# A change to a kernel

A Trainium2 kernel in Tile. Each change is traced through the code before it is run; then its result is given, and at the end why.

## The reference

~~~python
import numpy as np
import jax
import jax.numpy as jnp
def _softmax(x, axis=-1):
    return jax.nn.softmax(x, axis=axis)
def _gelu(x):
    return jax.nn.gelu(x, approximate=True)
def _silu(x):
    return jax.nn.silu(x)
def _sigmoid(x):
    return jax.nn.sigmoid(x)
def _layernorm(x, axis=-1, eps=1e-5):
    m = jnp.mean(x, axis=axis, keepdims=True)
    v = jnp.var(x, axis=axis, keepdims=True)
    return (x - m) / jnp.sqrt(v + eps)
def _scatter_add(tgt, idx, src, axis=0):
    return tgt.at[idx].add(src)
def _segment_sum(src, seg, n):
    return jax.ops.segment_sum(src, seg, n)
kernel_name = 'mk_conv_preact_d2_conv_nchw256_d268d0'
def setup_inputs(seed: int = 0):
    np.random.seed(seed)
    _w = jnp.asarray
    def _rec_inputs():
        import jax
        import jax.numpy as jnp
        _gk = jax.random.key(seed)
        x = 7.22e-05 + 1 * jax.random.normal(jax.random.fold_in(_gk, 1), (32, 256, 32, 32), jnp.float32)
        return x
    x = _rec_inputs()
    def _L0_conv_setup():
        import jax, jax.numpy as jnp
        import numpy as np
        EXP_BITS = 5
        MAN_BITS = 10
        STRIDE = 1
        PAD = 1
        def float_quantize(x, exp_bits=EXP_BITS, man=MAN_BITS):
            emax = 2 ** (exp_bits - 1) - 1
            emin = 1 - emax
            ax = jnp.abs(x)
            e = jnp.floor(jnp.log2(jnp.where(ax > 0, ax, 1.0)))
            e = jnp.clip(e, emin, emax)
            scale = jnp.exp2(e - man)
            q = jnp.round(x / scale) * scale
            maxval = (2.0 - 2.0 ** (-man)) * 2.0 ** emax
            q = jnp.clip(q, -maxval, maxval)
            return jnp.where(ax > 0, q, jnp.zeros_like(x))
        def quant_gemm(a, b):
            return float_quantize(float_quantize(a) @ float_quantize(b))
        def _unfold(x, kh, kw):
            p = jax.lax.conv_general_dilated_patches(x, (kh, kw), (STRIDE, STRIDE), [(PAD, PAD), (PAD, PAD)])
            B, CK, Ho, Wo = p.shape
            a = p.reshape(B, CK, Ho * Wo).transpose(0, 2, 1)
            return (a, Ho, Wo)
        key = jax.random.key(seed)
        k1, k2, k3 = jax.random.split(key, 3)
        B, C, H, W = (32, 256, 32, 32)
        O, K = (256, 3)
        fan_in = C * K * K
        bound = 1.0 / np.sqrt(fan_in)
        x = jax.random.normal(k1, (B, C, H, W), dtype=jnp.float32)
        weight = jax.random.uniform(k2, (O, C, K, K), dtype=jnp.float32, minval=-bound, maxval=bound)
        bias = jax.random.uniform(k3, (O,), dtype=jnp.float32, minval=-bound, maxval=bound)
        return {'x': x, 'weight': weight, 'bias': bias}
    _L0_conv_all = _L0_conv_setup()
    _L0_conv_in = {k: v for k, v in _L0_conv_all.items() if k in ('weight', 'bias', )}
    del _L0_conv_all
    def _L1_conv_setup():
        import jax, jax.numpy as jnp
        import numpy as np
        K = 7
        PAD = 3
        G = 16
        GC = 16
        BN_EPS = 1e-05
        key = jax.random.key(seed)
        ks = jax.random.split(key, 6)
        C = 256
        Cr = C // 4
        O2 = K * K * G
        x = jax.random.normal(ks[0], (4, C, 56, 56), dtype=jnp.float32)
        w1 = jax.random.normal(ks[1], (Cr, C), dtype=jnp.float32) * (1.0 / np.sqrt(C))
        bn_gamma = jnp.ones((Cr,), dtype=jnp.float32)
        bn_beta = jnp.zeros((Cr,), dtype=jnp.float32)
        bn_mean = jax.random.normal(ks[2], (Cr,), dtype=jnp.float32) * 0.1
        bn_var = jax.random.uniform(ks[3], (Cr,), dtype=jnp.float32, minval=0.5, maxval=1.5)
        w2 = jax.random.normal(ks[4], (O2, Cr), dtype=jnp.float32) * (1.0 / np.sqrt(Cr))
        b2 = jnp.zeros((O2,), dtype=jnp.float32)
        return {'x': x, 'w1': w1, 'bn_gamma': bn_gamma, 'bn_beta': bn_beta, 'bn_mean': bn_mean, 'bn_var': bn_var, 'w2': w2, 'b2': b2}
    _L1_conv_all = _L1_conv_setup()
    _L1_conv_in = {k: v for k, v in _L1_conv_all.items() if k in ('w1', 'bn_gamma', 'bn_beta', 'bn_mean', 'bn_var', 'w2', 'b2', )}
    del _L1_conv_all
    return {
        "x": x,
        "L0_conv_weight": _L0_conv_in["weight"],
        "L0_conv_bias": _L0_conv_in["bias"],
        "L1_conv_w1": _L1_conv_in["w1"],
        "L1_conv_bn_gamma": _L1_conv_in["bn_gamma"],
        "L1_conv_bn_beta": _L1_conv_in["bn_beta"],
        "L1_conv_bn_mean": _L1_conv_in["bn_mean"],
        "L1_conv_bn_var": _L1_conv_in["bn_var"],
        "L1_conv_w2": _L1_conv_in["w2"],
        "L1_conv_b2": _L1_conv_in["b2"],
    }
def reference(x, L0_conv_weight, L0_conv_bias, L1_conv_w1, L1_conv_bn_gamma, L1_conv_bn_beta, L1_conv_bn_mean, L1_conv_bn_var, L1_conv_w2, L1_conv_b2):
    import jax
    import jax.numpy as jnp
    def _L0_conv_ref(x, weight, bias):
        import jax, jax.numpy as jnp
        import numpy as np
        EXP_BITS = 5
        MAN_BITS = 10
        STRIDE = 1
        PAD = 1
        def float_quantize(x, exp_bits=EXP_BITS, man=MAN_BITS):
            emax = 2 ** (exp_bits - 1) - 1
            emin = 1 - emax
            ax = jnp.abs(x)
            e = jnp.floor(jnp.log2(jnp.where(ax > 0, ax, 1.0)))
            e = jnp.clip(e, emin, emax)
            scale = jnp.exp2(e - man)
            q = jnp.round(x / scale) * scale
            maxval = (2.0 - 2.0 ** (-man)) * 2.0 ** emax
            q = jnp.clip(q, -maxval, maxval)
            return jnp.where(ax > 0, q, jnp.zeros_like(x))
        def quant_gemm(a, b):
            return float_quantize(float_quantize(a) @ float_quantize(b))
        def _unfold(x, kh, kw):
            p = jax.lax.conv_general_dilated_patches(x, (kh, kw), (STRIDE, STRIDE), [(PAD, PAD), (PAD, PAD)])
            B, CK, Ho, Wo = p.shape
            a = p.reshape(B, CK, Ho * Wo).transpose(0, 2, 1)
            return (a, Ho, Wo)
        B = x.shape[0]
        O, C, kh, kw = weight.shape
        a, Ho, Wo = _unfold(x, kh, kw)
        a2 = a.reshape(B * Ho * Wo, C * kh * kw)
        w2 = weight.reshape(O, -1)
        out = quant_gemm(a2, w2.T) + bias[None, :]
        out = out.reshape(B, Ho * Wo, O).transpose(0, 2, 1)
        return out.reshape(B, O, Ho, Wo)
    def _L1_conv_ref(x, w1, bn_gamma, bn_beta, bn_mean, bn_var, w2, b2):
        import jax, jax.numpy as jnp
        import numpy as np
        K = 7
        PAD = 3
        G = 16
        GC = 16
        BN_EPS = 1e-05
        b, C, H, W = x.shape
        y = jnp.einsum('oc,bchw->bohw', w1, x)
        scale = bn_gamma * jax.lax.rsqrt(bn_var + BN_EPS)
        y = jax.nn.relu(y * scale[None, :, None, None] + (bn_beta - bn_mean * scale)[None, :, None, None])
        w = jnp.einsum('oc,bchw->bohw', w2, y) + b2[None, :, None, None]
        w = w.reshape(b, G, K * K, H, W)
        xp = jnp.pad(x, ((0, 0), (0, 0), (PAD, PAD), (PAD, PAD)))
        patches = jnp.stack([xp[:, :, i:i + H, j:j + W] for i in range(K) for j in range(K)], axis=2)
        patches = patches.reshape(b, G, GC, K * K, H, W)
        out = jnp.einsum('bgkhw,bgckhw->bgchw', w, patches)
        return out.reshape(b, C, H, W)
    def _gn(v, G=32, eps=1e-5):
        B_, C_, H_, W_ = v.shape
        g = v.reshape(B_, G, C_ // G, H_, W_)
        m = jnp.mean(g, axis=(2, 3, 4), keepdims=True)
        s = jnp.var(g, axis=(2, 3, 4), keepdims=True)
        return ((g - m) / jnp.sqrt(s + eps)).reshape(v.shape)
    def _ln_c(v, eps=1e-6):
        m = jnp.mean(v, axis=1, keepdims=True)
        s = jnp.var(v, axis=1, keepdims=True)
        return (v - m) / jnp.sqrt(s + eps)
    def _ln_t(v, eps=1e-5):
        m = jnp.mean(v, axis=-1, keepdims=True)
        s = jnp.var(v, axis=-1, keepdims=True)
        return (v - m) / jnp.sqrt(s + eps)
    def _to_tokens(v):
        B_, C_, H_, W_ = v.shape
        return v.reshape(B_, C_, H_ * W_).transpose(0, 2, 1)
    def _from_tokens(t, like):
        B_, C_, H_, W_ = like.shape
        return t.transpose(0, 2, 1).reshape(B_, C_, H_, W_)
    x = x + _L0_conv_ref(_gn(x), L0_conv_weight, L0_conv_bias)
    x = x + _L1_conv_ref(_gn(x), L1_conv_w1, L1_conv_bn_gamma, L1_conv_bn_beta, L1_conv_bn_mean, L1_conv_bn_var, L1_conv_w2, L1_conv_b2)
    return x
~~~

## The kernel

This version passes the check below.

~~~python
from contextlib import ExitStack
import concourse.bass as bass
import concourse.tile as tile
from concourse import mybir
from concourse.masks import make_identity
from concourse._compat import with_exitstack
F16 = mybir.dt.float16
F32 = mybir.dt.float32
AF = mybir.ActivationFunctionType
ALU = mybir.AluOpType
P = 128
B, C, H, W = 32, 256, 32, 32
N = H * W
NT = 512
RT = NT // W
CH = C // P
K0, PAD0 = 3, 1
K1, PAD1 = 7, 3
TAPS = K1 * K1
CR = 64
G = 16
GC = C // G
GN = 8
GN_EPS = 1e-5
BN_EPS = 1e-5
F16_MAX = 65504.0
XR = 4
M = H // XR
JB = W // XR
WIN = XR + K1 - 1
WB = G * WIN
WPIX = WIN * WB
SW = K1 * G
S = H + 2 * PAD1
T = 4
TW = P // T
PAIR = 3 * GC
PAIRS = G // 2
BANKS = N // NT
WR = 4
WC = 8
NBAND = 3
NPIX = 5
FRONT = -52
LOAD = -56
LEAD = 12
@with_exitstack
def tile_quant_conv_then_involution(
    ctx: ExitStack,
    tc: tile.TileContext,
    x: bass.AP,
    w0: bass.AP,
    bias0: bass.AP,
    w1: bass.AP,
    bn_gamma: bass.AP,
    bn_beta: bass.AP,
    bn_mean: bass.AP,
    bn_var: bass.AP,
    w2: bass.AP,
    b2: bass.AP,
    out: bass.AP,
):
    nc = tc.nc
    PSUM = bass.MemoryType.PSUM
    const = ctx.enter_context(tc.tile_pool(name="const", bufs=1))
    xpool = ctx.enter_context(tc.tile_pool(name="xpool", bufs=5))
    small = ctx.enter_context(tc.tile_pool(name="small", bufs=2))
    work = ctx.enter_context(tc.tile_pool(name="work", bufs=2))
    dram = ctx.enter_context(tc.tile_pool(name="dram", bufs=1, space=bass.MemoryType.DRAM))
    ps_w = ctx.enter_context(tc.tile_pool(name="ps_w", bufs=1, space=PSUM))
    ps_acc = ctx.enter_context(tc.tile_pool(name="ps_acc", bufs=1, space=PSUM))
    ps_c = ctx.enter_context(tc.tile_pool(name="ps_c", bufs=1, space=PSUM))
    ps_m = ctx.enter_context(tc.tile_pool(name="ps_m", bufs=1, space=PSUM))
    def load_x(b):
        xt = xpool.tile([P, CH, N], F32, tag="x", name=f"x_{b}")
        for h in range(CH):
            nc.sync.dma_start(xt[:, h], x[b, h * P : (h + 1) * P])
        return xt
    def rsqrt(v, shape, tag):
        s = small.tile(shape, F32, tag=f"{tag}_s", name=f"{tag}_s")
        nc.scalar.activation(s, v, AF.Sqrt)
        r = small.tile(shape, F32, tag=f"{tag}_r", name=f"{tag}_r")
        nc.vector.reciprocal(r, s)
        t = small.tile(shape, F32, tag=f"{tag}_t", name=f"{tag}_t")
        nc.vector.tensor_mul(t, r, r)
        nc.vector.tensor_mul(t, t, v)
        nc.vector.tensor_scalar(t, t, -0.5, 1.5, ALU.mult, ALU.add)
        o = small.tile(shape, F32, tag=f"{tag}_o", name=f"{tag}_o")
        nc.vector.tensor_mul(o, r, t)
        return o
    x_tiles = {0: load_x(0)}
    avg = const.tile([P, P], F32, name="avg")
    nc.gpsimd.memset(avg, 1.0 / (GN * N))
    avg_g = avg.rearrange("p (g r) -> p g r", r=GN)
    for base, mult, step in ((0, 1, -GN), (GN - 1, -1, GN)):
        nc.gpsimd.affine_select(
            out=avg_g,
            in_=avg_g,
            compare_op=ALU.is_ge,
            fill=0.0,
            base=base,
            pattern=[[step, P // GN], [0, GN]],
            channel_multiplier=mult,
        )
    ident = const.tile([P, P], F32, name="ident")
    make_identity(nc, ident)
    xq = const.tile([P, CH, H, W], F16, name="xq")
    eps = const.tile([P, 1], F32, name="eps")
    nc.gpsimd.memset(eps, GN_EPS)
    three_halves = const.tile([P, 1], F32, name="three_halves")
    nc.gpsimd.memset(three_halves, 1.5)
    y_sb = [const.tile([P, N // 2], F32, name=f"y_{i}") for i in range(2)]
    bands = [const.tile([P, W, G, WIN], F32, name=f"band_{i}") for i in range(NBAND)]
    for t in bands[CH:]:
        nc.gpsimd.memset(t, 0.0)
    pixels = [const.tile([P, 2, PAIRS, PAIR], F32, name=f"pixels_{i}") for i in range(NPIX)]
    for t in pixels:
        nc.gpsimd.memset(t, 0.0)
    w_sb = const.tile([P, 2, S, G, WIN], F32, name="w_sb")
    nc.vector.memset(w_sb, 0.0)
    wd = dram.tile([H, S, K1 + PAD1, WB], F32, name="wd")
    acc = [ps_acc.tile([P, BANKS, W, H // BANKS], F32, name=f"acc_{h}") for h in range(CH)]
    wq = const.tile([P, CH, K0 * K0, C], F16, name="wq")
    for kh in range(CH):
        wf = bands[kh].rearrange("p j g r -> p (j g r)")[:, : K0 * K0 * C].rearrange("p (k c) -> p k c", c=C)
        nc.sync.dma_start(wf, w0[kh * P : (kh + 1) * P])
        nc.vector.tensor_scalar(wq[:, kh], wf, F16_MAX, -F16_MAX, ALU.min, ALU.max)
        nc.gpsimd.memset(bands[kh], 0.0)
    w2_sb = const.tile([P, K1, SW], F32, name="w2_sb")
    for i in range(2):
        nc.sync.dma_start(w2_sb[i * CR : (i + 1) * CR], w2)
    b2_sb = const.tile([P, 2, SW], F32, name="b2_sb")
    for dj in range(K1):
        t, e = divmod(dj, 2)
        nc.sync.dma_start(b2_sb[t * TW : (t + 1) * TW, e], b2[dj].partition_broadcast(TW))
    bias_sb = const.tile([P, CH], F32, name="bias_sb")
    nc.sync.dma_start(bias_sb, bias0.rearrange("(h p) -> p h", p=P))
    w1_sb = const.tile([P, CH, CR], F32, name="w1_sb")
    nc.sync.dma_start(w1_sb, w1.rearrange("(h p) o -> p h o", p=P))
    bn = const.tile([P, 4], F32, name="bn")
    for i, v in enumerate((bn_gamma, bn_beta, bn_mean, bn_var)):
        for r in range(2):
            nc.sync.dma_start(bn[r * CR : (r + 1) * CR, i : i + 1], v.unsqueeze(1))
    bn_ve = const.tile([P, 1], F32, name="bn_ve")
    nc.vector.tensor_scalar(bn_ve, bn[:, 3:4], BN_EPS, None, ALU.add)
    bn_r = rsqrt(bn_ve, [P, 1], "bn")
    bn_scale = const.tile([P, 1], F32, name="bn_scale")
    nc.vector.tensor_mul(bn_scale, bn[:, 0:1], bn_r)
    bn_shift = const.tile([P, 1], F32, name="bn_shift")
    nc.vector.tensor_mul(bn_shift, bn[:, 2:3], bn_scale)
    nc.vector.tensor_sub(bn_shift, bn[:, 1:2], bn_shift)
    zeros = bands[NBAND - 1].rearrange("p j g r -> p (j g r)")
    n = H * S * WPIX // P
    flat = bass.AP(tensor=wd.tensor, offset=wd.offset, ap=[[n, P], [1, n]])
    for i in range(0, n, 4 * W * WB // 5):
        e = min(n, i + 4 * W * WB // 5)
        nc.sync.dma_start(flat[:, i:e], zeros[:, : e - i])
    class GroupNorm:
        def begin(self, parts):
            self.parts = parts
            self.sums = small.tile([P, parts, CH], F32, tag=f"sums_{parts}", name="sums")
        def add_up(self, src, part, h, n0, n1, func, bias=0.0):
            junk = work.tile([P, NT], F32, tag="qb", name="junk", bufs=1).bitcast(F16)
            nc.scalar.activation(
                junk[:, n0:n1], src[:, h, n0:n1], func, bias=bias, accum_out=self.sums[:, part, h : h + 1]
            )
        def group(self):
            pg = ps_m.tile([P, NT], F32, tag="m", name="pg")
            for i in range(self.parts):
                nc.tensor.matmul(
                    pg[:, :CH], avg, self.sums[:, i, :], start=i == 0, stop=i == self.parts - 1
                )
            return pg[:, :CH]
        def means(self):
            self.m = small.tile([P, CH], F32, tag="mean", name="mean")
            nc.scalar.mul(self.m, self.group(), -1.0)
        def squares(self, src):
            self.begin(1)
            for h in range(CH):
                self.add_up(src, 0, h, 0, N, AF.Square, self.m[:, h : h + 1])
        def variances(self):
            pv = self.group()
            self.s = small.tile([P, CH], F32, tag="s", name="s")
            nc.scalar.activation(self.s, pv, AF.Sqrt, bias=eps)
            self.ve = small.tile([P, CH], F32, tag="ve", name="ve")
            nc.scalar.activation(self.ve, pv, AF.Identity, bias=eps)
        def scales(self):
            self.r = small.tile([P, CH], F32, tag="r", name="r")
            nc.vector.reciprocal(self.r, self.s)
        def apply(self, parts):
            t = small.tile([P, CH], F32, tag="t", name="t")
            nc.scalar.activation(t, self.r, AF.Square)
            w = small.tile([P, CH], F32, tag="w", name="w")
            for h in range(CH):
                nc.scalar.mul(w[:, h : h + 1], t[:, h : h + 1], self.ve[:, h : h + 1])
            u = small.tile([P, CH], F32, tag="u", name="u")
            nc.scalar.activation(u, w, AF.Identity, bias=three_halves, scale=-0.5)
            rstd = small.tile([P, CH], F32, tag="rstd", name="rstd")
            off = small.tile([P, CH], F32, tag="off", name="off")
            for h in range(CH):
                one = slice(h, h + 1)
                nc.scalar.mul(rstd[:, one], u[:, one], self.r[:, one])
                nc.scalar.mul(off[:, one], self.m[:, one], rstd[:, one])
                for dst, src in parts:
                    nc.scalar.activation(dst(h), src(h), AF.Identity, bias=off[:, one], scale=rstd[:, one])
    LATER = 1
    CONV = (0, 9, 0, 9)
    def front(b):
        xt = x_tiles[b]
        def stages(n):
            for _ in range(n):
                yield
        gn = GroupNorm()
        gn.begin(1)
        for h in range(CH):
            gn.add_up(xt, 0, h, 0, N, AF.Identity)
        yield from stages(3)
        yield LATER
        gn.means()
        gn.squares(xt)
        yield from stages(2)
        yield LATER
        gn.variances()
        yield
        gn.scales()
        yield from stages(2)
        gn.apply([(lambda h: xq[:, h], lambda h: xt[:, h].rearrange("p (r c) -> p r c", c=W))])
        gn = GroupNorm()
        gn.begin(N // NT)
        units = [(nt, mh) for nt in range(N // NT) for mh in range(CH)]
        for s in range(4 * len(units) + 3):
            u, i = divmod(s, 4)
            if u < len(units):
                nt, mh = units[u]
                if i == 1:
                    pc = ps_c.tile([P, NT], F32, tag="pc", name="pc")
                for n in range(sum(CONV[:i]), sum(CONV[: i + 1])):
                    k = n if n < K0 * K0 else CH * K0 * K0 - 1 - n
                    kh, k = n // (K0 * K0), (k + K0 * K0 // 2) % (K0 * K0)
                    di, dj = k // K0 - PAD0, k % K0 - PAD0
                    r0, r1 = max(nt * RT, -di), min((nt + 1) * RT, H - di)
                    c0, c1 = max(0, -dj), min(W, W - dj)
                    nc.tensor.matmul(
                        pc.rearrange("p (r c) -> p r c", c=W)[:, r0 - nt * RT : r1 - nt * RT, c0:c1],
                        wq[:, kh, k, mh * P : (mh + 1) * P],
                        xq[:, kh, r0 + di : r1 + di, c0 + dj : c1 + dj],
                        start=n == 0,
                        stop=n == CH * K0 * K0 - 1,
                    )
            u, i = divmod(s - 4, 4)
            if 0 <= u < len(units) and i < 3:
                nt, mh = units[u]
                cols = slice(nt * NT, (nt + 1) * NT)
                if i == 0:
                    q = work.tile([P, NT], F16, tag="q", name="q", bufs=1)
                    nc.vector.tensor_scalar(q, pc, F16_MAX, -F16_MAX, ALU.min, ALU.max)
                    qb = work.tile([P, NT], F32, tag="qb", name="qb", bufs=1)
                    nc.scalar.activation(qb, q, AF.Identity, bias=bias_sb[:, mh : mh + 1])
                elif i == 1:
                    nc.vector.tensor_tensor(xt[:, mh, cols], qb, xt[:, mh, cols], ALU.add)
                else:
                    gn.add_up(xt, nt, mh, nt * NT, (nt + 1) * NT, AF.Identity)
            yield
        yield from stages(2)
        yield LATER
        gn.means()
        gn.squares(xt)
        yield from stages(2)
        yield LATER
        gn.variances()
        yield
        gn.scales()
        yield from stages(2)
        xn = work.tile([P, CH, N], F32, tag="xn", name=f"xn_{b}", bufs=1)
        gn.apply(
            [
                (
                    lambda h, q=q: xn[:, h].rearrange("p (m b q j) -> p q m b j", b=JB, q=XR, j=XR)[:, q],
                    lambda h, q=q: xt[:, h].rearrange("p (m q b j) -> p q m b j", q=XR, b=JB, j=XR)[:, q],
                )
                for q in range(XR)
            ]
        )
        yield from stages(3)
        py = ps_m.tile([P, NT], F32, tag="m", name="py")
        for m in range(M):
            for kh in range(CH):
                px = xn[:, kh, m * P : (m + 1) * P].rearrange("p (b q j) -> p q b j", q=XR, j=XR)
                for i in range(2):
                    nc.tensor.matmul(
                        py[i * CR : (i + 1) * CR, m * CR : (m + 1) * CR],
                        w1_sb[:, kh, :],
                        px[:, 2 * i : 2 * i + 2],
                        start=kh == 0,
                        stop=kh == CH - 1,
                    )
        nc.scalar.activation(y_sb[b % 2], py, AF.Relu, bias=bn_shift, scale=bn_scale)
        yield from stages(5)
        for m in range(0, M, 2):
            yield
            pt = ps_m.tile([P, 2, C], F32, tag="m", name="pt")
            for i in range(2):
                for h in range(CH):
                    nc.tensor.transpose(
                        pt[:, i, h * P : (h + 1) * P], xn[:, h, (m + i) * P : (m + i + 1) * P], ident
                    )
            to = pixels[(b * M + m) // 2 % NPIX].rearrange("p i a (v c) -> p (i a) v c", c=GC)
            nc.scalar.copy(to[:, :, ::2], pt.rearrange("p i (a v c) -> p (i a) v c", v=2, c=GC))
            yield
    def weights(b, r0):
        pws = [ps_w.tile([P, 2, 2, SW], F32, tag=f"pw{i}", name=f"pw{i}") for i in range(2)]
        for r in range(2):
            for t in range(T):
                for i in range(2):
                    half = slice(i * CR, (i + 1) * CR)
                    dj = slice(2 * t, min(2 * t + 2, K1))
                    nc.tensor.matmul(
                        pws[i][t * TW : (t + 1) * TW, r, : dj.stop - dj.start],
                        y_sb[b % 2][half, (r0 // 2 + r) * W : (r0 // 2 + r + 1) * W],
                        w2_sb[half, dj],
                        start=True,
                        stop=True,
                    )
        for i in range(2):
            for e in range(2):
                p = P if e == 0 else (K1 // 2) * TW
                to = w_sb[:p, e]
                to = bass.AP(
                    tensor=to.tensor,
                    offset=to.offset + (r0 + 2 * i) * WB + K1 - 1,
                    ap=[to.ap[0], [WB, 2], [WB - 1, K1], [WIN, G]],
                )
                by = "p r (d g) -> p r d g"
                bias = b2_sb[:p, e].unsqueeze(1).to_broadcast([p, 2, SW])
                nc.vector.tensor_tensor(
                    to, pws[i][:p, :, e].rearrange(by, g=G), bias.rearrange(by, g=G), ALU.add
                )
    def scatter(s0, s1):
        for dj in range(K1):
            t, e = divmod(dj, 2)
            to = bass.AP(
                tensor=wd.tensor,
                offset=wd.offset + s0 * S * WPIX + dj * WPIX + (K1 - 1 - dj) * WB,
                ap=[[WPIX, TW], [S * WPIX, s1 - s0], [1, WB]],
            )
            at = w_sb[t * TW : (t + 1) * TW, e, s0 + PAD1 : s1 + PAD1]
            nc.sync.dma_start(to, at.rearrange("p s g r -> p s (g r)"))
    def load_band(b, m):
        band = bands[(b * M + m) % NBAND]
        for jb in range(JB):
            j0, j1 = max(0, jb * XR - PAD1), min(W, jb * XR - PAD1 + WIN)
            first = j0 - (jb * XR - PAD1)
            src = bass.AP(
                tensor=wd.tensor,
                offset=wd.offset + (m * XR * S + jb * XR + PAD1) * WPIX + first * WB,
                ap=[[S * WPIX - 1, XR], [WPIX - WB, XR], [1, (j1 - j0) * WB]],
            )
            p = XR * XR
            nc.gpsimd.dma_start(
                band[jb * p : (jb + 1) * p, j0:j1].rearrange("p j g r -> p (j g r)"), src
            )
    def sums(b, m):
        band = bands[(b * M + m) % NBAND]
        px = pixels[(b * M + m) // 2 % NPIX][:, m % 2]
        top = m * XR - PAD1
        bank_rows = H // BANKS
        for h in range(CH):
            for v in range(2):
                cuts = [top, bank_rows, top + WIN] if v else [top, top + WIN - XR if m else top, bank_rows, top + WIN]
                cuts = sorted({min(max(r, 0), H) for r in cuts if top <= r <= top + WIN})
                for r0, r1 in zip(cuts, cuts[1:]):
                    k = r0 // bank_rows
                    first = max(0, (k * bank_rows - WIN + PAD1) // XR + 1)
                    last = min(M - 1, ((k + 1) * bank_rows - 1 + PAD1) // XR)
                    for t in range(T):
                        a = h * T + t
                        g = 2 * a + v
                        nc.tensor.matmul(
                            acc[h][t * TW : (t + 1) * TW, k, :, r0 - k * bank_rows : r1 - k * bank_rows],
                            px[:, a, v * GC : v * GC + TW],
                            band[:, :, g, r0 - top : r1 - top],
                            start=(m, v) == (first, 0),
                            stop=(m, v) == (last, 1),
                        )
    def finish(b, k):
        xt = x_tiles[b]
        cols = slice(k * NT, (k + 1) * NT)
        for h in range(CH):
            at = xt[:, h, cols].rearrange("p (r c) -> p r c", c=W)
            nc.vector.tensor_tensor(at, acc[h][:, k].rearrange("p c r -> p r c"), at, ALU.add)
        nc.sync.dma_start(out[b].rearrange("(h p) n -> p h n", p=P)[:, :, cols], xt[:, :, cols])
        if k == BANKS - 1:
            x_tiles.pop(b)
    per = 2 * M
    def due(n, lag):
        b, i = divmod(n - lag, per)
        return (b, i) if 0 <= b < B else (None, None)
    with tc.manual_schedule():
        fronts = {}
        for n in range(FRONT, B * per + 2):
            b, i = due(n, FRONT)
            if i == 0:
                fronts[b] = front(b)
            later = list(fronts)
            for part in range(2):
                for b in list(later):
                    got = next(fronts[b], fronts)
                    if got is fronts:
                        fronts.pop(b)
                    if got is not LATER:
                        later.remove(b)
            b, i = due(n, 0)
            if b is not None and i % 2 == 0:
                sums(b, i // 2)
            for k in range(BANKS):
                b, i = due(n, 2 * min(M - 1, ((k + 1) * (H // BANKS) - 1 + PAD1) // XR) + 1)
                if i == 0:
                    finish(b, k)
            b, i = due(n, -LEAD)
            if b is not None and i % 2 == 0:
                weights(b, i // 2 * WR)
            b, i = due(n, -LEAD + 1)
            if b is not None and i % (2 * WC // WR) == 2 * WC // WR - 2:
                r1 = (i // 2 + 1) * WR
                scatter(max(0, r1 - WC - PAD1), r1 - PAD1 if r1 < H else H)
            b, i = due(n, LOAD)
            if i == 0 and b > 0:
                x_tiles[b] = load_x(b)
            b, i = due(n, -2 * NBAND + 1)
            if b is not None and i % 2 == 0:
                load_band(b, i // 2)
_OUT = (B, C, H, W)
def kernel(**inputs):
    import numpy as np
    import concourse.bacc as bacc
    from concourse.bass_utils import run_bass_kernel_spmd
    v = {name: np.asarray(a) for name, a in inputs.items()}
    w2 = v["L1_conv_w2"].reshape(G, K1, K1, CR).transpose(3, 2, 1, 0).reshape(CR, K1, K1 * G)
    b2 = v["L1_conv_b2"].reshape(G, K1, K1).transpose(2, 1, 0).reshape(K1, K1 * G)
    laid_out = {
        "x": v["x"].reshape(B, C, N),
        "w0": v["L0_conv_weight"].transpose(1, 2, 3, 0).reshape(C, K0 * K0, C),
        "bias0": v["L0_conv_bias"],
        "w1": v["L1_conv_w1"].T,
        "bn_gamma": v["L1_conv_bn_gamma"],
        "bn_beta": v["L1_conv_bn_beta"],
        "bn_mean": v["L1_conv_bn_mean"],
        "bn_var": v["L1_conv_bn_var"],
        "w2": w2,
        "b2": b2,
    }
    nc = bacc.Bacc("TRN2", target_bir_lowering=False, num_devices=1)
    arrays, args = {}, []
    for name, a in laid_out.items():
        a = np.ascontiguousarray(a)
        arrays[f"in_{name}"] = a
        args.append(nc.dram_tensor(f"in_{name}", a.shape, mybir.dt.from_np(a.dtype), kind="ExternalInput").ap())
    args.append(nc.dram_tensor("out_0", (B, C, N), F32, kind="ExternalOutput").ap())
    with tile.TileContext(nc) as tc:
        tile_quant_conv_then_involution(tc, *args)
    r = run_bass_kernel_spmd(nc, [arrays], core_ids=[0])
    return r.results[0]["out_0"].reshape(_OUT)
~~~

## The check

Each version is built for the chip and then run in the instruction-level simulator with its race detector on. The run must end, and the outputs must be finite and agree with the reference within bounds. A version can fail by a data race, a semaphore race, a deadlock, NaN or inf, wrong values, a read of memory that it has not written, or a refusal by the build. The simulator fills memory that was never written with NaN and refuses most reads of bytes that still belong to an earlier tile. Tile gives a tile its slot at its first write; tiles of one tag take their slots in the order in which the code first writes them, while other ready work may be reordered; a deadlock over slots is found when the kernel is built.

## Change 1, to the kernel above

~~~diff
--- before.py
+++ after.py
@@ -39,11 +39,12 @@
 BANKS = N // NT
 WR = 4
 WC = 8
-NBAND = 3
-NPIX = 5
-FRONT = -52
-LOAD = -56
-LEAD = 12
+NBAND = 4
+NPIX = 6
+RING = 24
+FRONT = -58
+LOAD = -62
+LEAD = 16
 @with_exitstack
 def tile_quant_conv_then_involution(
     ctx: ExitStack,
@@ -116,7 +117,7 @@
     pixels = [const.tile([P, 2, PAIRS, PAIR], F32, name=f"pixels_{i}") for i in range(NPIX)]
     for t in pixels:
         nc.gpsimd.memset(t, 0.0)
-    w_sb = const.tile([P, 2, S, G, WIN], F32, name="w_sb")
+    w_sb = const.tile([P, 2, RING, G, WIN], F32, name="w_sb")
     nc.vector.memset(w_sb, 0.0)
     wd = dram.tile([H, S, K1 + PAD1, WB], F32, name="wd")
     acc = [ps_acc.tile([P, BANKS, W, H // BANKS], F32, name=f"acc_{h}") for h in range(CH)]
@@ -149,12 +150,14 @@
     bn_shift = const.tile([P, 1], F32, name="bn_shift")
     nc.vector.tensor_mul(bn_shift, bn[:, 2:3], bn_scale)
     nc.vector.tensor_sub(bn_shift, bn[:, 1:2], bn_shift)
-    zeros = bands[NBAND - 1].rearrange("p j g r -> p (j g r)")
-    n = H * S * WPIX // P
-    flat = bass.AP(tensor=wd.tensor, offset=wd.offset, ap=[[n, P], [1, n]])
-    for i in range(0, n, 4 * W * WB // 5):
-        e = min(n, i + 4 * W * WB // 5)
-        nc.sync.dma_start(flat[:, i:e], zeros[:, : e - i])
+    zeros = bands[NBAND - 1][:, :PAD1].rearrange("p j g r -> p (j g r)")
+    for col, cols, slot in ((0, S, K1), (PAD1, PAD1, 0), (W + PAD1 - 2, 1, K1 - PAD1)):
+        to = bass.AP(
+            tensor=wd.tensor,
+            offset=wd.offset + col * WPIX + slot * WB,
+            ap=[[S * WPIX, H], [WPIX, cols], [1, PAD1 * WB]],
+        )
+        nc.sync.dma_start(to, zeros[:H].unsqueeze(1).to_broadcast([H, cols, PAD1 * WB]))
     class GroupNorm:
         def begin(self, parts):
             self.parts = parts
@@ -187,7 +190,7 @@
         def scales(self):
             self.r = small.tile([P, CH], F32, tag="r", name="r")
             nc.vector.reciprocal(self.r, self.s)
-        def apply(self, parts):
+        def finish(self):
             t = small.tile([P, CH], F32, tag="t", name="t")
             nc.scalar.activation(t, self.r, AF.Square)
             w = small.tile([P, CH], F32, tag="w", name="w")
@@ -195,14 +198,16 @@
                 nc.scalar.mul(w[:, h : h + 1], t[:, h : h + 1], self.ve[:, h : h + 1])
             u = small.tile([P, CH], F32, tag="u", name="u")
             nc.scalar.activation(u, w, AF.Identity, bias=three_halves, scale=-0.5)
-            rstd = small.tile([P, CH], F32, tag="rstd", name="rstd")
-            off = small.tile([P, CH], F32, tag="off", name="off")
+            self.rstd = small.tile([P, CH], F32, tag="rstd", name="rstd")
+            self.off = small.tile([P, CH], F32, tag="off", name="off")
             for h in range(CH):
                 one = slice(h, h + 1)
-                nc.scalar.mul(rstd[:, one], u[:, one], self.r[:, one])
-                nc.scalar.mul(off[:, one], self.m[:, one], rstd[:, one])
-                for dst, src in parts:
-                    nc.scalar.activation(dst(h), src(h), AF.Identity, bias=off[:, one], scale=rstd[:, one])
+                nc.scalar.mul(self.rstd[:, one], u[:, one], self.r[:, one])
+                nc.scalar.mul(self.off[:, one], self.m[:, one], self.rstd[:, one])
+        def apply(self, h, parts):
+            one = slice(h, h + 1)
+            for dst, src in parts:
+                nc.scalar.activation(dst, src, AF.Identity, bias=self.off[:, one], scale=self.rstd[:, one])
     LATER = 1
     CONV = (0, 9, 0, 9)
     def front(b):
@@ -214,17 +219,21 @@
         gn.begin(1)
         for h in range(CH):
             gn.add_up(xt, 0, h, 0, N, AF.Identity)
-        yield from stages(3)
+            yield
+        yield
         yield LATER
         gn.means()
         gn.squares(xt)
-        yield from stages(2)
+        yield from stages(3)
         yield LATER
         gn.variances()
         yield
         gn.scales()
-        yield from stages(2)
-        gn.apply([(lambda h: xq[:, h], lambda h: xt[:, h].rearrange("p (r c) -> p r c", c=W))])
+        yield
+        gn.finish()
+        for h in range(CH):
+            yield
+            gn.apply(h, [(xq[:, h], xt[:, h].rearrange("p (r c) -> p r c", c=W))])
         gn = GroupNorm()
         gn.begin(N // NT)
         units = [(nt, mh) for nt in range(N // NT) for mh in range(CH)]
@@ -271,17 +280,14 @@
         yield
         gn.scales()
         yield from stages(2)
+        gn.finish()
         xn = work.tile([P, CH, N], F32, tag="xn", name=f"xn_{b}", bufs=1)
-        gn.apply(
-            [
-                (
-                    lambda h, q=q: xn[:, h].rearrange("p (m b q j) -> p q m b j", b=JB, q=XR, j=XR)[:, q],
-                    lambda h, q=q: xt[:, h].rearrange("p (m q b j) -> p q m b j", q=XR, b=JB, j=XR)[:, q],
-                )
-                for q in range(XR)
-            ]
-        )
-        yield from stages(3)
+        for h in range(CH):
+            yield
+            to = xn[:, h].rearrange("p (m b q j) -> p q m b j", b=JB, q=XR, j=XR)
+            at = xt[:, h].rearrange("p (m q b j) -> p q m b j", q=XR, b=JB, j=XR)
+            gn.apply(h, [(to[:, q], at[:, q]) for q in range(XR)])
+        yield from stages(2)
         py = ps_m.tile([P, NT], F32, tag="m", name="py")
         for m in range(M):
             for kh in range(CH):
@@ -324,27 +330,57 @@
         for i in range(2):
             for e in range(2):
                 p = P if e == 0 else (K1 // 2) * TW
-                to = w_sb[:p, e]
+                for r, rows, d0, d1, at in ring_pieces(b, r0 + 2 * i):
+                    to = w_sb[:p, e]
+                    to = bass.AP(
+                        tensor=to.tensor,
+                        offset=to.offset + at * WB + K1 - 1 - d0,
+                        ap=[to.ap[0], [WB, rows], [WB - 1, d1 - d0], [WIN, G]],
+                    )
+                    nc.vector.tensor_tensor(
+                        to,
+                        pws[i][:p, r : r + rows, e, d0 * G : d1 * G].rearrange("p r (d g) -> p r d g", g=G),
+                        b2_sb[:p, e, d0 * G : d1 * G]
+                        .unsqueeze(1)
+                        .to_broadcast([p, rows, (d1 - d0) * G])
+                        .rearrange("p r (d g) -> p r d g", g=G),
+                        ALU.add,
+                    )
+    def ring_pieces(b, r0):
+        def place(r, d):
+            s = r0 + r + d - PAD1
+            return (b * H + s) % RING if 0 <= s < H else None
+        def together(d):
+            return place(0, d) is not None and place(1, d) == place(0, d) + 1
+        pieces = []
+        for rows, ok in (
+            ((0, 2), together),
+            ((0, 1), lambda d: place(0, d) is not None and not together(d)),
+            ((1, 1), lambda d: place(1, d) is not None and not together(d)),
+        ):
+            d = 0
+            while d < K1:
+                d0 = d
+                while d < K1 and ok(d) and place(rows[0], d) == place(rows[0], d0) + d - d0:
+                    d += 1
+                if d > d0:
+                    pieces.append((*rows, d0, d, place(rows[0], d0)))
+                else:
+                    d += 1
+        return pieces
+    def scatter(b, s0, s1):
+        cut = s0 + -(b * H + s0) % RING
+        for f, l in ((s0, min(cut, s1)), (max(s0, cut), s1)) if s0 < cut < s1 else ((s0, s1),):
+            at = (b * H + f) % RING
+            for dj in range(K1):
+                t, e = divmod(dj, 2)
                 to = bass.AP(
-                    tensor=to.tensor,
-                    offset=to.offset + (r0 + 2 * i) * WB + K1 - 1,
-                    ap=[to.ap[0], [WB, 2], [WB - 1, K1], [WIN, G]],
+                    tensor=wd.tensor,
+                    offset=wd.offset + f * S * WPIX + dj * WPIX + (K1 - 1 - dj) * WB,
+                    ap=[[WPIX, TW], [S * WPIX, l - f], [1, WB]],
                 )
-                by = "p r (d g) -> p r d g"
-                bias = b2_sb[:p, e].unsqueeze(1).to_broadcast([p, 2, SW])
-                nc.vector.tensor_tensor(
-                    to, pws[i][:p, :, e].rearrange(by, g=G), bias.rearrange(by, g=G), ALU.add
-                )
-    def scatter(s0, s1):
-        for dj in range(K1):
-            t, e = divmod(dj, 2)
-            to = bass.AP(
-                tensor=wd.tensor,
-                offset=wd.offset + s0 * S * WPIX + dj * WPIX + (K1 - 1 - dj) * WB,
-                ap=[[WPIX, TW], [S * WPIX, s1 - s0], [1, WB]],
-            )
-            at = w_sb[t * TW : (t + 1) * TW, e, s0 + PAD1 : s1 + PAD1]
-            nc.sync.dma_start(to, at.rearrange("p s g r -> p s (g r)"))
+                rows = w_sb[t * TW : (t + 1) * TW, e, at : at + l - f]
+                nc.sync.dma_start(to, rows.rearrange("p s g r -> p s (g r)"))
     def load_band(b, m):
         band = bands[(b * M + m) % NBAND]
         for jb in range(JB):
@@ -422,7 +458,7 @@
             b, i = due(n, -LEAD + 1)
             if b is not None and i % (2 * WC // WR) == 2 * WC // WR - 2:
                 r1 = (i // 2 + 1) * WR
-                scatter(max(0, r1 - WC - PAD1), r1 - PAD1 if r1 < H else H)
+                scatter(b, max(0, r1 - WC - PAD1), r1 - PAD1 if r1 < H else H)
             b, i = due(n, LOAD)
             if i == 0 and b > 0:
                 x_tiles[b] = load_x(b)
~~~

### Trace

1. Hunks in order.
- Constants: `NBAND` 3→4, `NPIX` 5→6, `RING = 24`, `FRONT` -58, `LOAD` -62, `LEAD` 16.
- `w_sb` shrinks from 38 rows to a ring of 24.
- `wd` is zeroed in three patches instead of whole.
- GroupNorm: `apply` is split into `finish` and a per-half `apply`; `rstd` and `off` become attributes.
- `front`: stages spread out, affecting `xq`, `xn` and the tags in `small` and `work`.
- `weights` writes through `ring_pieces`; `scatter` takes `b` and cuts at the ring's end.

2. Space per partition, in bytes. xpool 40960; avg and ident 1024; xq 4096; y 4096; bands 4·20480 = 81920; pixels 6·3072 = 18432; w_sb 2·24·640 = 30720; wq 9216; w2 3136; b2 896; w1 512; work 2048+1024+8192 = 11264. The sum is 206272. Small tiles padded to 32 B add about 1250, giving about 207500. The Trainium skill's SBUF page gives about 208 KiB usable, 212992. It fits. PSUM stays at 2+4+1+1 = 8 banks.

3. Layout of `wd`. Element [s, c, column slot, g, row slot] belongs to output row s+rowslot-3. `scatter` writes column slot 6-dj at c = j+dj with j in 0..31, so slot k of column c is written when 0 ≤ c-6+k < 32. `load_band` reads pixel (q, j') from (c, slot first-j'), moved back q elements. Does it read anything that is neither scattered nor zeroed?
- jb=0, 7 slots: c=3 from slot 3, tail in (3,2); c=4 from slot 2, tail (4,1); c=5 from slot 1, tail (5,0); c=6 from slot 0, tail (5,9). The patch `(PAD1, PAD1, 0)` zeroes slots 0..2 of c=3..5, and `(0, S, K1)` zeroes slots 7..9 everywhere.
- jb=1: c=7 from slot 0, tail (6,9); c=10 starts at (9,7), tail (9,6), which is scattered with row slots 7..9 zero.
- jb=7, 7 slots: c=31 slots 0..6; j'=1 covers (31,9),(32,0..5); j'=2 covers (32,8..9),(33,0..4); j'=3 covers (33,7..9),(34,0..3) with tail (33,6). No scatter writes (33,6); the patch `(W + PAD1 - 2, 1, K1 - PAD1)` zeroes slots 4..6 of c=33.
Every byte read is covered. Scattering slot 4 of c=33 follows the zeroing in program order, and overlapping writes to the `wd` tile are ordered by Tile's tracking.

4. Zeroing operand: `bands[3][:, :3]` is 480 floats, `[:32]` broadcast to [32, cols, 480]; the destination has the same shape and names each element once. The skill's DMA page lets a source repeat. `bands[3]` is set by the loop over `bands[CH:]`.

5. `ring_pieces`. For b=0, r0=0: row 0 has s=d-3, valid for d≥3; row 1 for d≥2. `together` holds for d=3..6 and gives (0,2,3,7,0). Row 0 alone gives nothing; row 1 alone gives d=2, place 0: (1,1,2,3,0). Complete. Wrap, r0=22: s=19+d and 20+d. Together for d=0..3 (19..22), at d=4 places are 23 and 0, so separate, and d=5,6 are together at 0 and 1. Pieces are (0,2,0,4,19), (0,2,5,7,0), (0,1,4,5,23), (1,1,4,5,0). Complete. Bottom, r0=30: row 0 has s=27+d, valid to d=4; row 1 to d=3. Together d=0..3; row 0 alone at d=4. A None on the right compares unequal, so no error. The address `at * WB + K1 - 1 - d0` with step WB-1 lands on slot 6-d. The operands keep the old rank.

6. Stale ring slots: edge rows no longer hold zeros once the ring is reused. For image 1 row 0 (ring row 8), slots 0..2 keep image 0's row 8 values and reach `wd`. They stand for output rows -3..-1. `sums` clamps its cuts to 0..H, so m=0 reads r≥3 and m=7 reads r<7; row slot r-q then always names an output row inside the image, or a slot outside 0..6. Slots 7..9, which shifted reads hit as the previous group's tail, are never written after the memset. Harmless.

7. Ring capacity. Weights at n=16b+i-16, scatters (0,5),(5,13),(13,21),(21,32) at 16b-13, -9, -5, -1. Widest live span: before (5,13), rows 5..18, 14 rows. `-(b*H+s0) % RING` is the distance to the wrap: b=0, (21,32) gives cut 24, pieces at 21..23 and 0..7. b=1, s0=13: 45%24=21, cut 16, pieces (13,16),(16,21). The next image's first weights come at 16b, after the scatter at 16b-1.

8. `wd` and bands. `load_band(b,m)` runs at 16b+2m-7. m=1 (rows 4..7) at -5 follows the scatter at -9; m=3 at -1 follows -5; m=5 at +3 follows -1. Overwrites by image b+1 at +3, +7, +11, +15 follow the loads of those rows (last at -5, -1, +3, +7). Band k loads at 2k-7 and is used at 2k; k+4 loads at 2k+1. In order.

9. Stages of `front`, t = n-16b+58: sums 0,1; means 3; variances 6; scales 7; finish 8; xq halves 9,10; conv loop s at t=10+s through 28; means 31; variances 33; scales 34; finish 36; xn 37,38; py 40; pixels 46,48,50,52.
- Is `xq` overwritten while needed? The next front writes half 0 at this front's t=25, where s=15 reads half 1; half 1 is written at 26. The older front runs first in the dict as well. Closed.
- `xn` has one slot: last read t=52 (16b-6), next first write 16b-5. In order.
- y at 16b-18, weights from 16b-16.
- Pixels k at 16b-12+2k: reuse by six, k=1 read until 16b+6, overwritten at 16b+10; k=2 read until +10, overwritten at +20.

10. One-slot tag `qb`: qb is written at t=14,18,22,26 and read at 15,19,23,27. Could a junk tile between them cause a slot cycle? Junk phases mod 16 are 0,1,3,0,4,8,12,15. Phases 3 and 15 meet a read, but those `squares` come after `yield LATER`, in the second pass, while the read is in the first. No junk at phases 2, 6, 10, 14. No cycle.

11. `small`, two slots each: means live 3–8, 15–20, 19–24; `sums_1` 0–3, 3–6, 15–17, 16–19, 19–22; `rstd`/`off` 8–10 and 20–22; `ve` 6–8, 17–20, 22–24. The allocation two back is always finished. `ps_m` tiles are filled and drained inside one step.

12. x: loaded at 16b-62, last used 16b+15; b+5 loads at 16b+18. Five slots suffice, and load 1 at n=-46 is within the range that starts at -58.

13. Weighing: no fault was found. The riskiest new access is `load_band` reading a `wd` no longer wholly zeroed, above all the tail at (33,6); the patch `(W + PAD1 - 2, 1, K1 - PAD1)` closes it. Stale ring slots are closed by the clamp in `sums`. The forecast is a pass; the remaining doubt lies in the roughly 5 KiB space margin.

Verdict before the run: it passes the check (chance of passing: 91 in 100).

### Result

The version passed the check.

## Why change 1 passed

A near version produced NaN or inf:

~~~text
NonfiniteError: wd_120 has 6 nan elements, 0.033482142857142856%
~~~

From that version to this one:

~~~diff
--- before.py
+++ after.py
@@ -152,5 +152,5 @@
     nc.vector.tensor_sub(bn_shift, bn[:, 1:2], bn_shift)
     zeros = bands[NBAND - 1][:, :PAD1].rearrange("p j g r -> p (j g r)")
-    for col, cols, slot in ((0, S, K1), (PAD1, PAD1, 0)):
+    for col, cols, slot in ((0, S, K1), (PAD1, PAD1, 0), (W + PAD1 - 2, 1, K1 - PAD1)):
         to = bass.AP(
             tensor=wd.tensor,
~~~

The easiest place to break was `wd`. The old code zeroed all of it; the new code zeroes three patches and relies on `scatter` for the rest. `load_band` starts its source at `[[S * WPIX - 1, XR], [WPIX - WB, XR], ...]`, so pixel row q starts q elements early. For `jb` = 7 and the fourth pixel column the start is column 33, slot 7, so rows q = 1, 2, 3 take 1, 2 and 3 elements from the end of slot 6. `scatter` reaches column 33 only for slots 0 to 4. The entry `(W + PAD1 - 2, 1, K1 - PAD1)` zeroes slots 4 to 6 of that column and closes the gap.

The near version lacks only that entry. Its message counts 6 NaN elements, 0.033482…%, so the access holds 17920 elements: 16 pixels times 7 · 160. The 6 equals 1 + 2 + 3. The message does not name the load, but the counts fit this one exactly.

The rule comes from the checker: memory that was never written is filled with NaN. Stale ring slots stay harmless because `sums` clamps its cuts to 0 and `H`.

On a chip. No chip run of this version is shown, and a pass in the simulator leaves that open.

The trace in hindsight. The forecast was right. Step 3 decided it: it named the tail `(33,6)` as written by no scatter and quoted the patch that zeroes it, which is the exact line the near version lacks. Recounting the band and scatter times, the ring pieces, the stage times of `front`, the `qb` phases and the 206272 bytes finds no count false. One remark in step 5 is misworded: in `place(1, d) == place(0, d) + 1` the None that compares unequal stands on the left, and one on the right is kept out by the test `place(0, d) is not None`; the pieces it lists are right. The result settles the doubt left in step 13: the build accepted the space, with a margin of roughly 5 KiB. It also agrees with step 6, that stale ring values do not reach the output. Step 2's figure for the small tiles is an estimate.

To carry over. When a whole-buffer clear is replaced by clears of selected patches, list every element that the skewed reads touch, including the few elements before a start that a step of one less brings in, and match each to a write or a patch at both edges.
